# A change to a kernel

A Trainium2 kernel in raw Bass. Each change is traced through the code before it is run; then its result is given, and at the end why.

## The inputs

The reference program's inputs, by name, type and shape:

~~~text
L0_attn_hidden_states: float32 [4, 1024, 128]
L0_attn_Wq: float32 [128, 128]
L0_attn_bq: float32 [128]
L0_attn_Wk: float32 [8, 128]
L0_attn_Wv: float32 [8, 128]
L0_attn_bv: float32 [8]
L0_attn_Wo: float32 [128, 128]
L0_attn_bo: float32 [128]
L0_ffn_w_gate: int32 [384, 128]
L0_ffn_w_up: int32 [384, 128]
L0_ffn_w_down: int32 [128, 384]
L1_attn_Wq: float32 [128, 128]
L1_attn_bq: float32 [128]
L1_attn_Wk: float32 [128, 128]
L1_attn_bk: float32 [128]
L1_attn_Wv: float32 [128, 128]
L1_attn_bv: float32 [128]
L1_attn_Wo: float32 [128, 128]
L1_attn_bo: float32 [128]
L1_attn_beta: float32 [1]
L1_ffn_w_gate: int32 [384, 128]
L1_ffn_w_up: int32 [384, 128]
L1_ffn_w_down: int32 [128, 384]
~~~

## The kernel

This version passes the check below. Parts that the changes do not touch are left out, as marked.

~~~python
import numpy as np
import concourse.bass as bass
from concourse import mybir
from contextlib import ExitStack
F32 = mybir.dt.float32
BF16 = mybir.dt.bfloat16
I32 = mybir.dt.int32
ACT = mybir.ActivationFunctionType
ALU = mybir.AluOpType
AX = mybir.AxisListType
ds = bass.ds
B, T, D = 4, 1024, 128
P = 128
H0, HD = 16, 8
HID, BLK = 384, 3
NT = B * T // P
TPC = 4
CH = TPC * P
NC = B * T // CH
EPS = 1e-5
W_SCALE = float(np.float32(1.0 / 127.0))
Q_SCALE = HD ** -0.5
HG = 2
HPG = H0 // HG
PAIRS = B * HG
UNITS = 2 * PAIRS
KT = T // P
GROUPS = KT * 2
A_STEPS = TPC * HPG
AHEAD = 12
ROWS = 9 * HD
MROWS = 3
ARENA = 44 * CH
W_Q0, W_O0, W_Q1, W_K1, W_V1, W_O1, W_KV0 = range(7)
W_GATE, W_UP, W_DOWN = (7, 16), (10, 19), (13, 22)
NW = 25
def build(nc, x_in, Wq0, bq0, Wk0, Wv0, bv0, Wo0, bo0, wg0, wu0, wd0,
          Wq1, bq1, Wk1, bk1, Wv1, bv1, Wo1, bo1, beta1, wg1, wu1, wd1, out):
    ctx = ExitStack()
    with ctx:
        def sb(name, shape, dt=F32):
            return ctx.enter_context(nc.sbuf_tensor(name, shape, dt))
        def sem(name):
            return ctx.enter_context(nc.semaphore(name))
        q_scr = nc.dram_tensor("q_scr", [3 * HD, PAIRS, HPG, T], BF16, kind="Internal").ap()
        k_scr = nc.dram_tensor("k_scr", [3, B, HG, 32, T], BF16, kind="Internal").ap()
        c_scr = nc.dram_tensor("c_scr", [PAIRS, 2, P, CH], F32, kind="Internal").ap()
        r_scr = nc.dram_tensor("r_scr", [PAIRS, 2, 4, 2, CH], F32, kind="Internal").ap()
        n_scr = nc.dram_tensor("n_scr", [PAIRS, P // HG, T], F32, kind="Internal").ap()
        k_rd = k_scr.rearrange("n b g r t -> n (b g) r t")
        c_rd = c_scr.rearrange("i u (g r) t -> i u g r t", r=32)
        xres = sb("xres", [P, NT, D])
        xnT = sb("xnT", [P, B * T])
        wT = sb("wT", [P, NW, D])
        ident = sb("ident", [P, P])
        ones = sb("ones", [P, CH])
        ones_row = sb("ones_row", [MROWS, T], BF16)
        bo_b = sb("bo_b", [P, 2, D])
        cols = sb("cols", [P, 24])
        bq0c, kvbc, bq1c, bk1c, bv1c = (cols[:, n:n + 1] for n in range(5))
        bq1s, bk1s, be = (cols[:, n:n + 1] for n in range(5, 8))
        q_bias, k_bias = cols[:, 8:9], cols[:, 9:10]
        nq_bias, nk_bias, nbe = (cols[:, n:n + 1] for n in range(10, 13))
        dq_b, dk_b = cols[:, 13:14], cols[:, 14:15]
        stats = sb("stats", [P, NT, 6])
        mv = sb("mv", [P, NT, 2])
        rstd = sb("rstd", [P, NT])
        vare = sb("vare", [P, NT])
        tmp32 = sb("tmp32", [P, NT])
        probs = sb("probs", [P, 2, 4, CH])
        xn = probs[:, :, :, :].rearrange("p a b n -> p (a b n)").rearrange("p (n d) -> p n d", d=D)
        v_st = sb("v_st", [P, 2, KT, 2, 32])
        qa = sb("qa", [P, 2, HPG, CH], BF16)
        ka = sb("ka", [P, 2, T], BF16)
        qb = sb("qb", [P, 2, HPG, CH], BF16)
        kb = sb("kb", [P, 2, T], BF16)
        negmax = sb("negmax", [P, 2, HPG, TPC])
        w_diff = sb("w_diff", [P, 2, D // 2])
        nm_rest = sb("nm_rest", [32, P])
# ... lines 80 to 85 left out
        def carve(buffer, at):
            at = [at]
            def part(words):
                at[0] += words
                assert at[0] <= buffer.shape[-1], (at, buffer.shape)
                return buffer[:, at[0] - words:at[0]]
            return part
# ... lines 93 to 100 left out
        k_parts = part(3 * T // 2).bitcast(BF16).rearrange("p (n t) -> p n t", n=3)
        q_rest = part(2 * CH).rearrange("p (s t) -> p s t", s=2)
        q_parts = part(3 * CH).bitcast(BF16).rearrange("p (s n t) -> p s n t", s=2, n=3)
# ... lines 104 to 110 left out
        def two(n=1):
            return part(2 * n * CH).rearrange("p (s n t) -> p s n t", s=2, n=n)[:, :, 0 if n == 1 else slice(0, n), :]
        hid1, silu1, up1 = two(BLK), two(), two()
        (s_q, s_qn, s_k, s_kn, kv, kvn, c_kv, c_kvn, c_k, c_kn, p1, p2, p3, p4, attn) = (
# ... lines 115 to 121 left out
        ps = ctx.enter_context(nc.psum_tensor("ps", [P, 8, CH], F32))
# ... lines 123 to 126 left out
        wi_loaded = sem("wi_loaded")
        small_loaded = sem("small_loaded")
        stack_zeros = sem("stack_zeros")
        kb_ones = sem("kb_ones")
        wz_ready = sem("wz_ready")
        w_cast = sem("w_cast")
        w_turned = sem("w_turned")
        w_ready = sem("w_ready")
        wdiff_ready = sem("wdiff_ready")
        bq_scaled = sem("bq_scaled")
        bn_step = sem("bn_step")
        x_biased = sem("x_biased")
        stats_step = sem("stats_step")
        std_ready = sem("std_ready")
        xn_ready = sem("xn_ready")
        x_turned = sem("x_turned")
        xnT_ready = sem("xnT_ready")
        kv_proj = sem("kv_proj")
        kvT_ready = sem("kvT_ready")
        k_split = sem("k_split")
        k_done = sem("k_done")
        k_stored = sem("k_stored")
        v_turned = sem("v_turned")
        v_ones = sem("v_ones")
        v_all_ready = sem("v_all_ready")
        q_proj = sem("q_proj")
        q_f32 = sem("q_f32")
        q_step = sem("q_step")
        q_stored = [sem(f"q_stored{n}") for n in range(2)]
        be_step = sem("be_step")
        be_exp = sem("be_exp")
        a_in = [sem(f"a_in{n}") for n in range(2)]
        b_in = [sem(f"b_in{n}") for n in range(2)]
        m_in = [sem(f"m_in{n}") for n in range(2)]
        a_scores = sem("a_scores")
        max_taken = sem("max_taken")
        negmax_turned = sem("negmax_turned")
        nm_step = sem("nm_step")
        b_scores = sem("b_scores")
        exp_done = sem("exp_done")
        pv_done = sem("pv_done")
        ctx_taken = sem("ctx_taken")
        ctx_stored = [sem(f"ctx_stored{n}") for n in range(2)]
        sums_in = sem("sums_in")
# ... lines 171 to 200 left out
        def wait(eng, s, count):
            if not isinstance(count, int) or count > 0:
                eng.wait_ge(s, count)
        def address(eng, *aps):
            for ap in aps:
                if not isinstance(ap.offset, int):
                    eng.compute_val(ap.offset * mybir.dt.size(ap.dtype))
        def pairs(eng, body, first, last):
            for i in range(first):
                body(i)
            with eng.Fori(first, PAIRS - last) as i:
                body(i)
            for i in range(PAIRS - last, PAIRS):
                body(i)
        def batches(eng, body):
            body(0)
            with eng.Fori(1, B - 1) as b:
                body(b)
            body(B - 1)
        def is_first(b):
            return isinstance(b, int) and b == 0
        def is_last(b):
            return isinstance(b, int) and b == B - 1
        def is_last_pair(i):
            return isinstance(i, int) and i == PAIRS - 1
        def b_bank(i, g, k):
            if is_last_pair(i) and (g > A_OVER or g == A_OVER and k >= 2):
                return (4, 5, 0, 1)[k]
            return 4 + k % 2
        @block.sync
        def _(sp):
            for c in range(NC):
                sp.dma_start(xres[:, c * TPC:(c + 1) * TPC, :],
                             x_in.rearrange("b t d -> (b t) d")[c * CH:(c + 1) * CH, :]
                             .rearrange("(n p) d -> p n d", p=P)).then_inc(x_loaded[c], 16)
            sp.wait_ge(k_done, 1)
            for p in range(3):
                for g in range(HG):
                    sp.dma_start(k_scr[p, :, g, :, :], k_parts[:, p, :]).then_inc(k_stored, 16)
            def store_q(c):
                b, tc = divmod(c, 2)
                sp.wait_ge(q_step, 4 * c + 4)
                for p in range(3):
                    dst = bass.AP(tensor=q_scr.tensor,
                                  offset=(p * HD * PAIRS + b * HG) * HPG * T + tc * CH,
                                  ap=[[T, H0], [PAIRS * HPG * T, HD], [1, CH]])
                    sp.dma_start(dst, q_parts[:, tc, p, :]).then_inc(q_stored[tc], 16)
            store_q(0)
            store_q(1)
            sp.wait_ge(k_stored, 16 * 3 * HG)
            for tc in range(2):
                sp.wait_ge(q_stored[tc], 48)
            def stacks(q_dst, k_dst, i, par):
                q_src = q_scr[:, ds(i, 1), :, par * CH:(par + 1) * CH].squeeze(1)
                moves = [(q_dst[24 * n:24 * n + 24, par, :, :], q_src) for n in range(3)]
                for n in range(3):
                    src = k_rd[n, ds(i, 1), 0:HD, :].squeeze(0).unsqueeze(0).broadcast_to([3, HD, T])
                    moves.append((k_dst[24 * n:24 * n + 24, par, :], src))
                address(sp, *(src for _, src in moves))
                return moves
            def load_a(i, par):
                u = 2 * i + par
                moves = stacks(qa, ka, i, par)
                wait(sp, a_scores, A_STEPS * (u - 1))
                for dst, src in moves:
                    sp.dma_start(dst, src).then_inc(a_in[par], 16)
            def load_b(i, par):
                u = 2 * i + par
                moves = stacks(qb, kb, i, par)
                moves.append((v_st[:, par, :, :, :].rearrange("p k s c -> p (k s c)"),
                              v_all[:, ds(i, 1), :, :, :].rearrange("p i k s c -> p (i k s c)")))
                wait(sp, pv_done, GROUPS * (u - 1))
                for dst, src in moves:
                    sp.dma_start(dst, src).then_inc(b_in[par], 16)
            def load_m(i, par):
                u = 2 * i + par
                sp.wait_ge(nm_step, 4 * u + 4)
                for p in range(MROWS):
                    sp.dma_start(qb[ROWS + p:ROWS + p + 1, par, :, :],
                                 nm_parts[:, par, p, :]).then_inc(m_in[par], 16)
            def store_ctx(i, par):
                dst = c_scr[ds(i, 1), par, :, :].squeeze(0)
                address(sp, dst)
                sp.wait_ge(ctx_taken, 2 * i + par + 1)
                sp.dma_start(dst, ctx_raw[:, par, :]).then_inc(ctx_stored[par], 16)
            def load_sums(p):
                src = c_scr[ds(p, 1), :, :, :]
                src = bass.AP(tensor=c_scr.tensor, offset=src.offset + 16 * CH,
                              ap=[[32 * CH, 8], [64, 16], [1, 64]])
                address(sp, src)
                for n in range(2):
                    sp.wait_ge(ctx_stored[n], 16 * (p + 1))
                sp.dma_start(sums[:, :], src).then_inc(sums_in, 16)
            def store_rsum(p):
                dst = r_scr[ds(p, 1)].squeeze(0).rearrange("u g s (a t) -> (u g s a) t", t=64)
                address(sp, dst)
                sp.wait_ge(rsum_ready, p + 1)
                sp.dma_start(dst, rsum[:, :]).then_inc(rsum_stored, 16)
            def load_ctx(p):
                moves = []
                for par in range(2):
                    for s in range(2):
                        rows = slice(32 * s, 32 * s + 32)
                        moves.append((ctx_in[rows, par, :], c_rd[ds(p, 1), par, :, 8 * s:8 * s + 8, :].squeeze(0)))
                        moves.append((rec_in[rows, par, :], r_scr[ds(p, 1), par, :, s, :].squeeze(0).unsqueeze(1)
                                      .broadcast_to([4, HD, CH])))
                address(sp, *(src for _, src in moves))
                sp.wait_ge(rsum_stored, 16 * (p + 1))
                for dst, src in moves:
                    sp.dma_start(dst, src).then_inc(ctx_loaded, 16)
            def store_ctx_n(p):
                dst = n_scr[ds(p, 1)].squeeze(0)
                address(sp, dst)
                sp.wait_ge(ctx_n_ready, p + 1)
                sp.dma_start(dst, ctx_n.rearrange("p u t -> p (u t)")).then_inc(ctx_n_stored, 16)
            sp.wait_ge(kb_ones, 32)
            load_a(0, 0)
            load_a(0, 1)
            sp.wait_ge(v_ones, 3)
            sp.wait_ge(v_all_ready, 8)
            load_b(0, 0)
            for c in range(2, NC):
                store_q(c)
            load_m(0, 0)
            for tc in range(2):
                sp.wait_ge(q_stored[tc], 48 * B)
            load_a(1, 0)
            def load_cn(b):
                src = n_scr[ds(2 * b, 2)].rearrange("i r t -> (i r) t")
                if b == 0:
                    sp.wait_ge(a_scores, A_STEPS * UNITS)
                sp.wait_ge(ctx_n_stored, 16 * min(2 * b + 2, PAIRS))
                wait(sp, proj_done, 2 * b)
                sp.dma_start(cn, src).then_inc(cn_loaded, 16)
            def during(i):
                last = isinstance(i, int) and i + 1 >= PAIRS
                last2 = isinstance(i, int) and i + 2 >= PAIRS
                if not is_first(i):
                    store_ctx(i - 1, 1)
                load_b(i, 1)
                if not is_first(i):
# ... lines 342 to 361 left out
            def store(b, tc):
                dst = out[ds(b, 1), tc * CH:(tc + 1) * CH, :].squeeze(0).rearrange("(n p) d -> p n d", p=P)
                address(sp, dst)
                sp.wait_ge(x_added[1], 2 * b + tc + 1)
                sp.dma_start(dst, result[:, tc, :, :]).then_inc(out_stored[tc], 16)
            load_cn(1)
            store_ctx(PAIRS - 1, 1)
            load_sums(PAIRS - 1)
            store_rsum(PAIRS - 1)
            load_ctx(PAIRS - 1)
            store_ctx_n(PAIRS - 1)
            for b in range(2, B + 2):
                if b < B:
# ... lines 375 to 377 left out
            for tc in range(2):
                sp.wait_ge(out_stored[tc], 16 * B)
        def add_y0(pool, c):
            pool.wait_ge(y_taken, c + 1)
            pool.wait_ge(x_biased, c + 1)
            tiles = xres[:, TPC * c:TPC * (c + 1), :]
            nc.gpsimd.tensor_tensor(tiles, tiles, y_sb[:, c % 2, :].rearrange("p (n d) -> p n d", d=D),
                                    ALU.add).then_inc(x_added[0], 1)
        @block.gpsimd
        def _(pool):
            nc.gpsimd.memset(ident[:, :], 0.0).then_inc(ident_ready, 1)
            nc.gpsimd.memset(ones[:, :], 1.0).then_inc(consts_ready, 1)
            nc.gpsimd.memset(ones_row[:, :], 1.0).then_inc(consts_ready, 1)
            for stack in (qa, ka, qb, kb):
                nc.gpsimd.memset(stack[:].bitcast(F32), 0.0).then_inc(stack_zeros, 1)
            nc.gpsimd.memset(v_all[:, :, :, :, :], 0.0).then_inc(v_ones, 1)
            pool.wait_ge(ident_ready, 1)
            nc.gpsimd.affine_select(out=ident[:, :], in_=ident[:, :], compare_op=ALU.not_equal, fill=1.0,
                                    base=0, pattern=[[-1, P]], channel_multiplier=1).then_inc(ident_ready, 1)
            pool.wait_ge(v_ones, 1)
            for s in range(2):
                nc.gpsimd.memset(v_all[:, :, :, s, 16 + s:17 + s], 1.0).then_inc(v_ones, 1)
            pool.wait_ge(small_loaded, 16 * 15)
            for c in range(NC):
                pool.wait_ge(xn_ready, TPC * (c + 1))
                tiles = xres[:, TPC * c:TPC * (c + 1), :]
                nc.gpsimd.tensor_tensor(tiles, tiles, bo_b[:, 0, :].unsqueeze(1).broadcast_to([P, TPC, D]),
                                        ALU.add).then_inc(x_biased, 1)
            def hidden(layer, c, tc, act_g, up, hid):
                wait(pool, y_done[layer], c - 1)
                for k in range(BLK):
                    n = BLK * c + k
                    slot = (BLK * tc + k) % 2
                    pool.wait_ge(gu_taken[layer], 2 * n + 2)
                    nc.gpsimd.tensor_tensor(hid[:, tc, k, :], act_g[:, slot, :], up[:, slot, :],
                                            ALU.mult).then_inc(h_ready[layer], 1)
            for c in range(NC):
                hidden(0, c, c % 2, silu0, up0, hid0)
                if c:
                    add_y0(pool, c - 1)
            add_y0(pool, NC - 1)
            def normalise(p):
                pool.wait_ge(ctx_loaded, 128 * (p + 1))
                wait(pool, ctx_n_stored, 16 * p)
                nc.gpsimd.tensor_tensor(ctx_n, ctx_in, rec_in, ALU.mult).then_inc(ctx_n_ready, 1)
            normalise(0)
            with pool.Fori(1, PAIRS) as p:
                normalise(p)
            def combine(b, tc):
                c = 2 * b + tc
                n = 6 * c
                pool.wait_ge(scans, 4 * c + 4)
                wait(pool, attn_ready, c - 1)
                for a, (dst, other, runs) in enumerate(((p3, p4, (c_k, c_kn)), (p1, p2, (c_kv, c_kvn)))):
                    for d, q, run in ((dst, s_q, runs[0]), (other, s_qn, runs[1])):
                        nc.gpsimd.tensor_tensor(d[:, tc, :], q[:, tc, :], run[:, tc, :],
                                                ALU.mult).then_inc(pool_step, 1)
                    pool.wait_ge(pool_step, n + 3 * a + 2)
                    nc.gpsimd.tensor_tensor(dst[:, tc, :], dst[:, tc, :], other[:, tc, :],
                                            ALU.add).then_inc(pool_step, 1)
            def mix(b):
                for tc in range(2):
                    hidden(1, 2 * b + tc, tc, silu1, up1, hid1)
                    combine(b, tc)
            batches(pool, mix)
        @block.scalar
        def _(act):
            act.wait_ge(wz_ready, 1)
            for s, w in ((W_Q0, Wq0), (W_O0, Wo0), (W_Q1, Wq1), (W_K1, Wk1), (W_V1, Wv1), (W_O1, Wo1)):
                act.dma_start(w_nat[:, s, :], w).then_inc(w_loaded, 16)
            act.dma_start(w_nat[0:HD, W_KV0, :], Wk0).then_inc(w_loaded, 16)
            act.dma_start(w_nat[HD:2 * HD, W_KV0, :], Wv0).then_inc(w_loaded, 16)
            for n, (g, u, d) in enumerate(((wg0, wu0, wd0), (wg1, wu1, wd1))):
                at = 9 * n
                act.dma_start(w_int[:, at:at + 3, :], g.rearrange("(n p) d -> p n d", p=P)).then_inc(wi_loaded, 16)
                act.dma_start(w_int[:, at + 3:at + 6, :], u.rearrange("(n p) d -> p n d", p=P)).then_inc(wi_loaded, 16)
                act.dma_start(w_int[:, at + 6:at + 9, :], d.rearrange("p (n d) -> p n d", d=D)).then_inc(wi_loaded, 16)
            def col(v):
                return v.rearrange("(d a) -> d a", a=1)
            act.dma_start(bq0c, col(bq0)).then_inc(small_loaded, 16)
            for b in range(B):
                act.dma_start(cols[32 * b + HD:32 * b + 2 * HD, 1:2], col(bv0)).then_inc(small_loaded, 16)
            act.dma_start(bq1c, col(bq1)).then_inc(small_loaded, 16)
            act.dma_start(bk1c, col(bk1)).then_inc(small_loaded, 16)
            act.dma_start(bv1c, col(bv1)).then_inc(small_loaded, 16)
            for n, v in ((5, bq1), (6, bk1)):
                for j in range(2):
                    with nc.allow_non_contiguous_dma(reason="64 single elements"):
                        act.dma_start(cols[j:P:2, n:n + 1], col(v)[1 - j:P:2, :]).then_inc(small_loaded, 16)
            act.dma_start(be, beta1.partition_broadcast(P)).then_inc(small_loaded, 16)
            act.dma_start(bo_b[:, 0, :], bo0.partition_broadcast(P)).then_inc(small_loaded, 16)
            act.dma_start(bo_b[:, 1, :], bo1.partition_broadcast(P)).then_inc(small_loaded, 16)
            act.wait_ge(consts_ready, 2)
            act.wait_ge(stack_zeros, 4)
            for par in range(2):
                act.dma_start(kb[ROWS:ROWS + MROWS, par, :], ones_row[:, :]).then_inc(kb_ones, 16)
            act.wait_ge(stats_step, 2 * NT + 1)
            nc.scalar.activation(rstd[:, :], vare[:, :], ACT.Sqrt).then_inc(std_ready, 1)
            for g in range((NW + 3) // 4):
                n = min(4, NW - 4 * g)
                act.wait_ge(w_turned, g + 1)
                nc.scalar.copy(wT[:, 4 * g:4 * g + n, :], ps[:, g % 2, 0:n * D].rearrange("p (n d) -> p n d", d=D)
                               ).then_inc(w_ready, 1)
            for c in range(NC):
                act.wait_ge(x_turned, c + 1)
                nc.scalar.copy(xnT[:, c * CH:(c + 1) * CH], ps[:, 2 + c % 2, :]).then_inc(xnT_ready, 1)
            act.wait_ge(small_loaded, 16 * 15)
            for h in range(2):
                act.wait_ge(kv_proj, h + 1)
                nc.scalar.activation(kvT[:, h * CH:(h + 1) * CH], ps[:, 6 + h, :], ACT.Identity,
                                     bias=kvbc).then_inc(kvT_ready, 1)
            act.wait_ge(bq_scaled, 1)
            for c in range(NC):
                act.wait_ge(q_proj, c + 1)
                nc.scalar.activation(qf[:, c, :], ps[:, c % 4, :], ACT.Identity, bias=bq0c,
                                     scale=Q_SCALE).then_inc(q_f32, 1)
            def silu_and_up(layer, c, tc, banks, act_g, up):
                for k in range(BLK):
                    n = BLK * c + k
                    slot = (BLK * tc + k) % 2
                    wait(act, h_ready[layer], n - 1)
                    for r in range(2):
                        act.wait_ge(gu_done[layer], 2 * n + r + 1)
                        src = ps[:, banks[(2 * (BLK * tc + k) + r) % 3], :]
                        if r == 0:
                            nc.scalar.activation(act_g[:, slot, :], src, ACT.Silu).then_inc(gu_taken[layer], 1)
                        else:
                            nc.scalar.copy(up[:, slot, :], src).then_inc(gu_taken[layer], 1)
            def take_y0(c):
                act.wait_ge(y_done[0], c + 1)
                wait(act, x_added[0], c - 1)
                nc.scalar.copy(y_sb[:, c % 2, :], ps[:, 6, :]).then_inc(y_taken, 1)
# ... lines 510 to 513 left out
            take_y0(NC - 1)
            nc.scalar.activation(be, be, ACT.Exp).then_inc(be_exp, 1)
            def std1(b):
                act.wait_ge(ln_step, LN_STEPS * b + bt + 1)
                nc.scalar.activation(rstd[:, 0:bt], vare[:, 0:bt], ACT.Sqrt).then_inc(std1_ready, 1)
            def take_xnT1(b):
                for n in range(2):
                    act.wait_ge(x1_turned, 2 * b + n + 1)
                    nc.scalar.copy(xnT[:, n * CH:(n + 1) * CH], ps[:, 3 - n, :]).then_inc(xnT1_ready, 1)
            def take_ctx(i, par):
                u = 2 * i + par
                act.wait_ge(pv_done, GROUPS * (u + 1))
                wait(act, ctx_stored[par], 16 * i)
                nc.scalar.copy(ctx_raw[:, par, :], ps[:, 6 + par, :]).then_inc(ctx_taken, 1)
# ... lines 528 to 545 left out
            def mix(b):
                for tc in range(2):
# ... lines 548 to 550 left out
                    nc.scalar.activation(s_q[:, tc, :], ps[:, 0, :], ACT.Sigmoid, bias=q_bias,
                                         scale=be).then_inc(sig_ready, 1)
                    nc.scalar.activation(s_qn[:, tc, :], ps[:, 0, :], ACT.Sigmoid, bias=nq_bias,
                                         scale=nbe).then_inc(sig_ready, 1)
                    act.wait_ge(qk1_done, 2 * c + 2)
                    wait(act, scans, 4 * (c - 1))
                    nc.scalar.activation(s_k[:, tc, :], ps[:, 1, :], ACT.Sigmoid, bias=k_bias,
                                         scale=be).then_inc(sig_ready, 1)
                    nc.scalar.activation(s_kn[:, tc, :], ps[:, 1, :], ACT.Sigmoid, bias=nk_bias,
                                         scale=nbe).then_inc(sig_ready, 1)
# ... lines 561 to 567 left out
        def _(dve):
            nc.vector.memset(w_nat[:, W_KV0, :], 0.0)
            nc.vector.memset(cols[:, :], 0.0).then_inc(wz_ready, 1)
            def invert_std(r, v, t, s, n):
                nc.vector.reciprocal(r, r).then_inc(s, 1)
                dve.wait_ge(s, n + 1)
                nc.vector.tensor_tensor(t, r, r, ALU.mult).then_inc(s, 1)
                dve.wait_ge(s, n + 2)
                nc.vector.scalar_tensor_tensor(out=t, in0=t, scalar=-0.5, in1=v, op0=ALU.mult,
                                               op1=ALU.mult).then_inc(s, 1)
                dve.wait_ge(s, n + 3)
                nc.vector.scalar_tensor_tensor(out=r, in0=t, scalar=1.5, in1=r, op0=ALU.add,
                                               op1=ALU.mult).then_inc(s, 1)
                dve.wait_ge(s, n + 4)
            for t in range(NT):
                if t % TPC == 0:
                    dve.wait_ge(x_loaded[t // TPC], 16)
                nc.vector.bn_stats(stats[:, t, :], xres[:, t, :]).then_inc(stats_step, 1)
            for t in range(NT):
                dve.wait_ge(stats_step, NT)
                nc.vector.bn_aggr(mv[:, t, :], stats[:, t, :]).then_inc(stats_step, 1)
            dve.wait_ge(stats_step, 2 * NT)
            nc.vector.tensor_scalar(vare[:, :], mv[:, :, 1], EPS, None, ALU.add).then_inc(stats_step, 1)
            dve.wait_ge(wi_loaded, 16 * 6)
            nc.vector.tensor_scalar(w_nat[:, 7:NW, :], w_int[:, :, :], W_SCALE, None, ALU.mult).then_inc(w_cast, 1)
            dve.wait_ge(std_ready, 1)
            invert_std(rstd[:, :], vare[:, :], tmp32[:, :], stats_step, 2 * NT + 1)
            for t in range(NT):
                nc.vector.tensor_scalar(xn[:, t, :], xres[:, t, :], mv[:, t, 0:1], rstd[:, t:t + 1],
                                        ALU.subtract, ALU.mult).then_inc(xn_ready, 1)
            dve.wait_ge(small_loaded, 16 * 15)
            nc.vector.tensor_scalar(bq0c, bq0c, Q_SCALE, None, ALU.mult).then_inc(bq_scaled, 1)
            for n, s in enumerate((W_Q1, W_K1)):
                dve.wait_ge(w_ready, 1)
                v = wT[:, s, :].rearrange("p (h e) -> p h e", e=2)
                t = w_diff[:, n, :]
                nc.vector.tensor_tensor(t, v[:, :, 0], v[:, :, 1], ALU.subtract).then_inc(wdiff_ready, 1)
                dve.wait_ge(wdiff_ready, 3 * n + 1)
                nc.vector.tensor_copy(v[:, :, 0], t).then_inc(wdiff_ready, 1)
                nc.vector.tensor_scalar(v[:, :, 1], t, -1.0, None, ALU.mult).then_inc(wdiff_ready, 1)
            dve.wait_ge(kvT_ready, 2)
            nc.vector.tensor_copy(k_parts[:, 0, :], kvT[:, :]).then_inc(k_split, 1)
            dve.wait_ge(k_split, 1)
            nc.vector.tensor_tensor(k_rest[:, :], kvT[:, :], k_parts[:, 0, :], ALU.subtract).then_inc(k_split, 1)
            dve.wait_ge(k_split, 2)
            nc.vector.tensor_copy(k_parts[:, 1, :], k_rest[:, :]).then_inc(k_split, 1)
            dve.wait_ge(k_split, 3)
            nc.vector.tensor_tensor(k_parts[:, 2, :], k_rest[:, :], k_parts[:, 1, :], ALU.subtract).then_inc(k_done, 1)
            def split_q(c):
                s = c % 2
                dve.wait_ge(q_f32, c + 1)
                wait(dve, q_stored[s], 48 * (c // 2))
                nc.vector.tensor_copy(q_parts[:, s, 0, :], qf[:, c, :]).then_inc(q_step, 1)
                dve.wait_ge(q_step, 4 * c + 1)
                nc.vector.tensor_tensor(q_rest[:, s, :], qf[:, c, :], q_parts[:, s, 0, :],
                                        ALU.subtract).then_inc(q_step, 1)
                dve.wait_ge(q_step, 4 * c + 2)
                nc.vector.tensor_copy(q_parts[:, s, 1, :], q_rest[:, s, :]).then_inc(q_step, 1)
                dve.wait_ge(q_step, 4 * c + 3)
                nc.vector.tensor_tensor(q_parts[:, s, 2, :], q_rest[:, s, :], q_parts[:, s, 1, :],
                                        ALU.subtract).then_inc(q_step, 1)
            split_q(0)
            split_q(1)
            dve.wait_ge(v_ones, 3)
            for h in range(2):
                dve.wait_ge(v_turned, h + 1)
                src = ps[:, 6 + h, :].rearrange("p (k b c) -> p b k c", b=B, c=32)[:, :, :, HD:2 * HD]
                for s in range(2):
                    for g in range(HG):
                        nc.vector.tensor_copy(v_all[:, g:PAIRS:HG, 4 * h:4 * h + 4, s, HD * s:HD * s + HD],
                                              src).then_inc(v_all_ready, 1)
            def max_step(a, pos):
                par, s = divmod(pos, A_STEPS)
                tt, h = divmod(s, HPG)
                dve.wait_ge(a_scores, a + 1)
                slot = 2 * (pos % 2)
                nc.vector.tensor_reduce(negmax[:, par, h, tt:tt + 1], ps[:, slot:slot + 2, :], AX.XY,
                                        ALU.max, negate=True).then_inc(max_taken, 1)
            def split_max(i, par, step):
                u = 2 * i + par
                src = ps[0:32, 6 + par, 0:P]
                parts = nm_parts[:, par, :, :]
                if step == 0:
                    wait(dve, m_in[par], 48 * i)
                    dve.wait_ge(negmax_turned, u + 1)
                    nc.vector.tensor_copy(parts[:, 0, :], src).then_inc(nm_step, 1)
                    return
                dve.wait_ge(nm_step, 4 * u + step)
                if step == 1:
                    nc.vector.tensor_tensor(nm_rest[:, :], src, parts[:, 0, :], ALU.subtract).then_inc(nm_step, 1)
                if step == 2:
                    nc.vector.tensor_copy(parts[:, 1, :], nm_rest[:, :]).then_inc(nm_step, 1)
# ... lines 660 to 668 left out
            def invert_sums(p):
                dve.wait_ge(sums_in, 16 * (p + 1))
                wait(dve, rsum_stored, 16 * p)
                nc.vector.reciprocal(rsum[:, :], sums[:, :]).then_inc(rsum_ready, 1)
            def maxima(i):
                for g in range(2 * GROUPS):
                    for r in range(2):
                        x = START_A + 2 * g + r
                        a = 2 * A_STEPS * i + x
                        if not (isinstance(a, int) and a >= UNITS * A_STEPS):
                            max_step(a, x % (2 * A_STEPS))
                        par, step = divmod(2 * (g - TURN_MAX) + r, 2 * GROUPS)
                        if 0 <= step < 4 and not (par and is_last_pair(i)):
                            split_max(i + par, 1 - par, step)
                    if g == 9 and not is_first(i):
                        invert_sums(i - 1)
            pairs(dve, maxima, 1, 1)
            dve.wait_ge(be_exp, 1)
            nc.vector.tensor_tensor(dq_b, bq1c, bq1s, ALU.subtract).then_inc(be_step, 1)
            nc.vector.tensor_tensor(dk_b, bk1c, bk1s, ALU.subtract).then_inc(be_step, 1)
            dve.wait_ge(be_step, 2)
            nc.vector.tensor_tensor(q_bias, dq_b, be, ALU.mult).then_inc(be_step, 1)
            nc.vector.tensor_tensor(k_bias, dk_b, be, ALU.mult).then_inc(be_step, 1)
            nc.vector.tensor_scalar(nbe, be, -1.0, None, ALU.mult).then_inc(be_step, 1)
            dve.wait_ge(be_step, 4)
            nc.vector.tensor_scalar(nq_bias, q_bias, -1.0, None, ALU.mult).then_inc(be_step, 1)
            nc.vector.tensor_scalar(nk_bias, k_bias, -1.0, None, ALU.mult).then_inc(be_step, 1)
            def add_proj(b, n):
                if n == 0:
                    wait(dve, xn1_ready, bt * b)
                    wait(dve, x1_biased, 2 * b)
                dve.wait_ge(proj_done, 2 * b + n + 1)
                nc.vector.tensor_tensor(x1[:, TPC * n:TPC * n + TPC, :], xres[:, ds(bt * b + TPC * n, TPC), :],
                                        ps[:, 3, :].rearrange("p (n d) -> p n d", d=D),
                                        ALU.add).then_inc(proj_added, 1)
            def statistics(b):
# ... lines 705 to 714 left out
                dve.wait_ge(ln_step, LN_STEPS * b + bt)
                nc.vector.tensor_scalar(vare[:, 0:bt], mv1[:, :, 1], EPS, None, ALU.add).then_inc(ln_step, 1)
            def normalise(b):
                dve.wait_ge(std1_ready, b + 1)
                invert_std(rstd[:, 0:bt], vare[:, 0:bt], tmp32[:, 0:bt], ln_step, LN_STEPS * b + bt + 1)
                wait(dve, x1_turned, 2 * b)
                for t in range(bt):
                    nc.vector.tensor_scalar(xn1[:, t, :], x1[:, t, :], mv1[:, t, 0:1], rstd[:, t:t + 1],
                                            ALU.subtract, ALU.mult).then_inc(xn1_ready, 1)
# ... lines 724 to 738 left out
            def divide(b, tc):
                c = 2 * b + tc
                dve.wait_ge(pool_step, 6 * c + 3)
                nc.vector.reciprocal(p4[:, tc, :], p3[:, tc, :]).then_inc(rden_ready, 1)
                dve.wait_ge(pool_step, 6 * c + 6)
                wait(dve, y_done[1], c - 1)
                dve.wait_ge(rden_ready, c + 1)
                nc.vector.tensor_tensor(attn[:, tc, :], p1[:, tc, :], p4[:, tc, :], ALU.mult).then_inc(attn_ready, 1)
            def add_y1(tc, b):
                wait(dve, out_stored[tc], 16 * b)
                dve.wait_ge(x1_biased, 2 * b + 2)
                dve.wait_ge(y_done[1], 2 * b + tc + 1)
                nc.vector.tensor_tensor(result[:, tc, :, :], xres[:, ds(bt * b + TPC * tc, TPC), :],
                                        ps[:, 7, :].rearrange("p (n d) -> p n d", d=D),
                                        ALU.add).then_inc(x_added[1], 1)
# ... lines 754 to 779 left out
        def _(pe):
            def turn(dst, src):
                return nc.tensor.transpose(dst, src, ident[:, :])
            pe.wait_ge(ident_ready, 2)
            pe.wait_ge(w_loaded, 16 * 8)
            pe.wait_ge(wz_ready, 1)
            for g in range((NW + 3) // 4):
                if g == 1:
# ... lines 788 to 816 left out
            def gate_or_up(layer, n, at, bank, rhs):
                k, r = at // 2 % BLK, at % 2
                wait(pe, gu_taken[layer], n - 2)
                nc.tensor.matmul(ps[:, bank, :], wT[:, (W_GATE, W_UP)[r][layer] + k, :], rhs,
                                 start=True, stop=True).then_inc(gu_done[layer], 1)
# ... lines 822 to 839 left out
            def project_ctx(b, n):
                if n == 0:
                    pe.wait_ge(cn_loaded, 16 * (b + 1))
                    wait(pe, xnT1_ready, 2 * b)
                else:
                    pe.wait_ge(proj_added, 2 * b + 1)
                for t in range(TPC):
                    last = nc.tensor.matmul(ps[:, 3, t * D:(t + 1) * D],
                                            cn[:, n * CH + t * P:n * CH + (t + 1) * P], wT[:, W_O0, :],
                                            start=True, stop=True)
                last.then_inc(proj_done, 1)
            def turn_xn1(b, n):
                pe.wait_ge(xn1_ready, bt * b + TPC * (n + 1))
                if n == 0:
                    pe.wait_ge(proj_added, 2 * b + 2)
                else:
                    wait(pe, kv_ready, 4 * b)
                for t in range(TPC):
                    last = turn(ps[:, 3 - n, t * P:(t + 1) * P], xn1[:, n * TPC + t, :])
                last.then_inc(x1_turned, 1)
            def a_step(a, pos, loads):
                par, s = divmod(pos, A_STEPS)
                tt, h = divmod(s, HPG)
                if s == 0:
                    pe.wait_ge(a_in[par], A_LOADS * (loads + 1))
                wait(pe, max_taken, a - 1)
                for half in range(2):
                    last = nc.tensor.matmul(ps[:, 2 * (pos % 2) + half, :], qa[:, par, h, tt * P:(tt + 1) * P],
                                            ka[:, par, half * CH:(half + 1) * CH], start=True, stop=True)
                last.then_inc(a_scores, 1)
            def turn_max(i, par):
                u = 2 * i + par
                pe.wait_ge(max_taken, A_STEPS * (u + 1))
                if is_first(u):
                    pe.wait_ge(y_taken, NC)
                wait(pe, ctx_taken, u - 1)
                turn(ps[0:32, 6 + par, 0:P], negmax[:, par, :, :].rearrange("p h t -> p (h t)")
                     ).then_inc(negmax_turned, 1)
            def b_pair(i, g, k2):
# ... lines 879 to 881 left out
                if u_g == 0 and k2 == 0:
                    pe.wait_ge(b_in[par], B_LOADS * (i + 1))
                    pe.wait_ge(m_in[par], 48 * (i + 1))
                for j in range(2):
                    k = 2 * k2 + j
                    if is_last_pair(i) and (g > A_OVER or g == A_OVER and k2 == 1):
                        if g == A_OVER and j == 0:
                            pe.wait_ge(max_taken, A_STEPS * UNITS)
                        else:
                            wait(pe, exp_done, 4 * n + k - 3)
# ... lines 892 to 896 left out
            def pv(i, g):
                n = 2 * GROUPS * i + g
                par, u_g = divmod(g, GROUPS)
                kt, slot = divmod(u_g, 2)
                pe.wait_ge(exp_done, 4 * n + 4)
                if u_g == 0:
                    pe.wait_ge(nm_step, 4 * (2 * i + par) + 4)
                for q in range(4):
                    last = nc.tensor.matmul(ps[32 * q:32 * q + 32, 6 + par, :], v_st[:, par, kt, slot, :],
                                            probs[:, g % 2, q, :], start=(u_g == 0), stop=(u_g == GROUPS - 1))
                last.then_inc(pv_done, 1)
# ... lines 908 to 948 left out
            def qkv(b, tc):
                c = 2 * b + tc
                rhs = xnT[:, tc * CH:(tc + 1) * CH]
                if tc == 0:
                    pe.wait_ge(xnT1_ready, 2 * b + 2)
                if not is_first(c):
                    pe.wait_ge(sig_ready, 4 * c - 2)
                nc.tensor.matmul(ps[:, 0, :], wT[:, W_Q1, :], rhs, start=True, stop=True).then_inc(qk1_done, 1)
                wait(pe, sig_ready, 4 * c)
                nc.tensor.matmul(ps[:, 1, :], wT[:, W_K1, :], rhs, start=True, stop=True).then_inc(qk1_done, 1)
                wait(pe, kv_ready, 2 * c)
                nc.tensor.matmul(ps[:, 2, :], wT[:, W_V1, :], rhs, start=True, stop=True).then_inc(v1_done, 1)
            def gates_and_ups(b, tc):
                for r in range(2 * BLK):
                    at = 2 * BLK * tc + r
                    gate_or_up(1, 4 * BLK * b + at, at, GU1_BANKS[at % 3], xnT[:, tc * CH:(tc + 1) * CH])
            def project(b, tc):
                c = 2 * b + tc
                pe.wait_ge(h_ready[1], BLK * (c + 1))
                pe.wait_ge(attn_ready, c + 1)
                wait(pe, x_added[1], c)
                for n in range(TPC):
                    dst = ps[:, 7, n * D:(n + 1) * D]
                    for k in range(BLK):
                        nc.tensor.matmul(dst, hid1[:, tc, k, n * P:(n + 1) * P], wT[:, W_DOWN[1] + k, :],
                                         start=(k == 0), stop=False)
                    last = nc.tensor.matmul(dst, attn[:, tc, n * P:(n + 1) * P], wT[:, W_O1, :],
                                            start=False, stop=True)
                last.then_inc(y_done[1], 1)
            pe.wait_ge(ctx_taken, UNITS)
            pe.wait_ge(wdiff_ready, 6)
            def mix(b):
# ... lines 981 to 983 left out
                if not is_first(b):
                    project(b - 1, 0)
                gates_and_ups(b, 0)
                if not is_last(b):
                    project_ctx(b + 1, 1)
                qkv(b, 1)
                if not is_first(b):
                    project(b - 1, 1)
                gates_and_ups(b, 1)
                if not is_last(b):
                    for n in range(2):
                        turn_xn1(b + 1, n)
            batches(pe, mix)
            for tc in range(2):
                project(B - 1, tc)
A_LOADS, B_LOADS = 16 * 6, 16 * 7
TURN_MAX_FIRST = A_STEPS + 2
START_A = A_STEPS + AHEAD
PIECES_STEPS = 32
PIECES_FIRST = 20
GU0_BANKS, GU1_BANKS = (4, 5, 7), (4, 5, 6)
TURN_MAX = 11
A_OVER = 11
PROJECT_AT, STD_AT, TURN_AT = 13, 17, 21
LN_STEPS = 2 * TPC + 1 + 4
_INS = ['L0_attn_hidden_states', 'L0_attn_Wq', 'L0_attn_bq', 'L0_attn_Wk', 'L0_attn_Wv', 'L0_attn_bv',
        'L0_attn_Wo', 'L0_attn_bo', 'L0_ffn_w_gate', 'L0_ffn_w_up', 'L0_ffn_w_down', 'L1_attn_Wq',
        'L1_attn_bq', 'L1_attn_Wk', 'L1_attn_bk', 'L1_attn_Wv', 'L1_attn_bv', 'L1_attn_Wo', 'L1_attn_bo',
        'L1_attn_beta', 'L1_ffn_w_gate', 'L1_ffn_w_up', 'L1_ffn_w_down']
def kernel(**inputs):
    import numpy as _np
# ... lines 1015 to 1019 left out
    for name in _INS:
        a = _np.ascontiguousarray(inputs[name])
        arrays[f"in_{name}_dram"] = a
        args.append(nc.dram_tensor(f"in_{name}_dram", a.shape, _mybir.dt.from_np(a.dtype), kind="ExternalInput").ap())
    args.append(nc.dram_tensor("out_0_dram", (B, T, D), F32, kind="ExternalOutput").ap())
    build(nc, *args)
    r = _run(nc, [arrays], core_ids=[0])
    return r.results[0]["out_0_dram"]
~~~

## The check

Each version is built for the chip and then run in the instruction-level simulator with its race detector on. The run must end, and the outputs must be finite and agree with the reference within bounds. A version can fail by a data race, a semaphore race, a deadlock, NaN or inf, wrong values, a read of memory that it has not written, or a refusal by the build. The simulator fills memory that was never written with NaN and refuses most reads of bytes that still belong to an earlier tile.

## Change 1, to the kernel above

~~~diff
--- before.py
+++ after.py
@@ -42,12 +42,13 @@
             return ctx.enter_context(nc.sbuf_tensor(name, shape, dt))
         def sem(name):
             return ctx.enter_context(nc.semaphore(name))
-        q_scr = nc.dram_tensor("q_scr", [3 * HD, PAIRS, HPG, T], BF16, kind="Internal").ap()
-        k_scr = nc.dram_tensor("k_scr", [3, B, HG, 32, T], BF16, kind="Internal").ap()
+        q_scr = nc.dram_tensor("q_scr", [HD, 3, UNITS, HPG, CH], BF16, kind="Internal").ap()
+        k_scr = nc.dram_tensor("k_scr", [B, HG, HD, 3, T], BF16, kind="Internal").ap()
         c_scr = nc.dram_tensor("c_scr", [PAIRS, 2, P, CH], F32, kind="Internal").ap()
         r_scr = nc.dram_tensor("r_scr", [PAIRS, 2, 4, 2, CH], F32, kind="Internal").ap()
         n_scr = nc.dram_tensor("n_scr", [PAIRS, P // HG, T], F32, kind="Internal").ap()
-        k_rd = k_scr.rearrange("n b g r t -> n (b g) r t")
+        q_rd = q_scr.rearrange("d m u h t -> d m u (h t)")
+        k_rd = k_scr.rearrange("b g d n t -> (b g) d n t")
         c_rd = c_scr.rearrange("i u (g r) t -> i u g r t", r=32)
         xres = sb("xres", [P, NT, D])
         xnT = sb("xnT", [P, B * T])
@@ -145,14 +146,14 @@
         kvT_ready = sem("kvT_ready")
         k_split = sem("k_split")
         k_done = sem("k_done")
-        k_stored = sem("k_stored")
+        k_stored = [sem(f"k_stored{n}") for n in range(HG)]
         v_turned = sem("v_turned")
         v_ones = sem("v_ones")
         v_all_ready = sem("v_all_ready")
         q_proj = sem("q_proj")
         q_f32 = sem("q_f32")
         q_step = sem("q_step")
-        q_stored = [sem(f"q_stored{n}") for n in range(2)]
+        q_stored = [[sem(f"q_stored{n}_{g}") for g in range(HG)] for n in range(2)]
         be_step = sem("be_step")
         be_exp = sem("be_exp")
         a_in = [sem(f"a_in{n}") for n in range(2)]
@@ -233,31 +234,21 @@
                 sp.dma_start(xres[:, c * TPC:(c + 1) * TPC, :],
                              x_in.rearrange("b t d -> (b t) d")[c * CH:(c + 1) * CH, :]
                              .rearrange("(n p) d -> p n d", p=P)).then_inc(x_loaded[c], 16)
-            sp.wait_ge(k_done, 1)
-            for p in range(3):
-                for g in range(HG):
-                    sp.dma_start(k_scr[p, :, g, :, :], k_parts[:, p, :]).then_inc(k_stored, 16)
-            def store_q(c):
+            def store_k(g):
+                src = k_parts.rearrange("(b r) n t -> b r n t", b=B)[:, 0:HD, :, :]
+                sp.wait_ge(k_done, 1)
+                sp.dma_start(k_scr[:, g, :, :, :], src).then_inc(k_stored[g], 16)
+            def store_q(c, g):
                 b, tc = divmod(c, 2)
+                dst = q_scr[:, :, 2 * (HG * b + g) + tc, :, :].rearrange("d m h t -> h d m t")
+                rows = slice(HPG * HD * g, HPG * HD * (g + 1))
                 sp.wait_ge(q_step, 4 * c + 4)
-                for p in range(3):
-                    dst = bass.AP(tensor=q_scr.tensor,
-                                  offset=(p * HD * PAIRS + b * HG) * HPG * T + tc * CH,
-                                  ap=[[T, H0], [PAIRS * HPG * T, HD], [1, CH]])
-                    sp.dma_start(dst, q_parts[:, tc, p, :]).then_inc(q_stored[tc], 16)
-            store_q(0)
-            store_q(1)
-            sp.wait_ge(k_stored, 16 * 3 * HG)
-            for tc in range(2):
-                sp.wait_ge(q_stored[tc], 48)
+                sp.dma_start(dst, q_parts[rows, tc, :, :]).then_inc(q_stored[tc][g], 16)
             def stacks(q_dst, k_dst, i, par):
-                q_src = q_scr[:, ds(i, 1), :, par * CH:(par + 1) * CH].squeeze(1)
-                moves = [(q_dst[24 * n:24 * n + 24, par, :, :], q_src) for n in range(3)]
-                for n in range(3):
-                    src = k_rd[n, ds(i, 1), 0:HD, :].squeeze(0).unsqueeze(0).broadcast_to([3, HD, T])
-                    moves.append((k_dst[24 * n:24 * n + 24, par, :], src))
-                address(sp, *(src for _, src in moves))
-                return moves
+                q_src = q_rd[:, :, ds(2 * i + par, 1), :].squeeze(2).unsqueeze(1).broadcast_to([HD, 3, 3, HPG * CH])
+                k_src = k_rd[ds(i, 1)].squeeze(0).unsqueeze(2).broadcast_to([HD, 3, 3, T])
+                address(sp, q_src, k_src)
+                return [(q_dst[0:ROWS, par, :, :].rearrange("p h t -> p (h t)"), q_src), (k_dst[0:ROWS, par, :], k_src)]
             def load_a(i, par):
                 u = 2 * i + par
                 moves = stacks(qa, ka, i, par)
@@ -314,16 +305,28 @@
                 sp.wait_ge(ctx_n_ready, p + 1)
                 sp.dma_start(dst, ctx_n.rearrange("p u t -> p (u t)")).then_inc(ctx_n_stored, 16)
             sp.wait_ge(kb_ones, 32)
+            store_k(0)
+            store_q(0, 0)
+            sp.wait_ge(k_stored[0], 16)
+            sp.wait_ge(q_stored[0][0], 16)
             load_a(0, 0)
+            store_q(1, 0)
+            sp.wait_ge(q_stored[1][0], 16)
             load_a(0, 1)
             sp.wait_ge(v_ones, 3)
             sp.wait_ge(v_all_ready, 8)
             load_b(0, 0)
+            store_k(1)
+            for c in range(2):
+                store_q(c, 1)
             for c in range(2, NC):
-                store_q(c)
+                for g in range(HG):
+                    store_q(c, g)
             load_m(0, 0)
+            sp.wait_ge(k_stored[1], 16)
             for tc in range(2):
-                sp.wait_ge(q_stored[tc], 48 * B)
+                for g in range(HG):
+                    sp.wait_ge(q_stored[tc][g], 16 * B)
             load_a(1, 0)
             def load_cn(b):
                 src = n_scr[ds(2 * b, 2)].rearrange("i r t -> (i r) t")
@@ -397,6 +400,21 @@
             pool.wait_ge(v_ones, 1)
             for s in range(2):
                 nc.gpsimd.memset(v_all[:, :, :, s, 16 + s:17 + s], 1.0).then_inc(v_ones, 1)
+            def col(v):
+                return v.rearrange("(d a) -> d a", a=1)
+            pool.dma_start(bq0c, col(bq0)).then_inc(small_loaded, 16)
+            for b in range(B):
+                pool.dma_start(cols[32 * b + HD:32 * b + 2 * HD, 1:2], col(bv0)).then_inc(small_loaded, 16)
+            pool.dma_start(bq1c, col(bq1)).then_inc(small_loaded, 16)
+            pool.dma_start(bk1c, col(bk1)).then_inc(small_loaded, 16)
+            pool.dma_start(bv1c, col(bv1)).then_inc(small_loaded, 16)
+            for n, v in ((5, bq1), (6, bk1)):
+                for j in range(2):
+                    with nc.allow_non_contiguous_dma(reason="64 single elements"):
+                        pool.dma_start(cols[j:P:2, n:n + 1], col(v)[1 - j:P:2, :]).then_inc(small_loaded, 16)
+            pool.dma_start(be, beta1.partition_broadcast(P)).then_inc(small_loaded, 16)
+            pool.dma_start(bo_b[:, 0, :], bo0.partition_broadcast(P)).then_inc(small_loaded, 16)
+            pool.dma_start(bo_b[:, 1, :], bo1.partition_broadcast(P)).then_inc(small_loaded, 16)
             pool.wait_ge(small_loaded, 16 * 15)
             for c in range(NC):
                 pool.wait_ge(xn_ready, TPC * (c + 1))
@@ -452,27 +470,12 @@
                 act.dma_start(w_int[:, at:at + 3, :], g.rearrange("(n p) d -> p n d", p=P)).then_inc(wi_loaded, 16)
                 act.dma_start(w_int[:, at + 3:at + 6, :], u.rearrange("(n p) d -> p n d", p=P)).then_inc(wi_loaded, 16)
                 act.dma_start(w_int[:, at + 6:at + 9, :], d.rearrange("p (n d) -> p n d", d=D)).then_inc(wi_loaded, 16)
-            def col(v):
-                return v.rearrange("(d a) -> d a", a=1)
-            act.dma_start(bq0c, col(bq0)).then_inc(small_loaded, 16)
-            for b in range(B):
-                act.dma_start(cols[32 * b + HD:32 * b + 2 * HD, 1:2], col(bv0)).then_inc(small_loaded, 16)
-            act.dma_start(bq1c, col(bq1)).then_inc(small_loaded, 16)
-            act.dma_start(bk1c, col(bk1)).then_inc(small_loaded, 16)
-            act.dma_start(bv1c, col(bv1)).then_inc(small_loaded, 16)
-            for n, v in ((5, bq1), (6, bk1)):
-                for j in range(2):
-                    with nc.allow_non_contiguous_dma(reason="64 single elements"):
-                        act.dma_start(cols[j:P:2, n:n + 1], col(v)[1 - j:P:2, :]).then_inc(small_loaded, 16)
-            act.dma_start(be, beta1.partition_broadcast(P)).then_inc(small_loaded, 16)
-            act.dma_start(bo_b[:, 0, :], bo0.partition_broadcast(P)).then_inc(small_loaded, 16)
-            act.dma_start(bo_b[:, 1, :], bo1.partition_broadcast(P)).then_inc(small_loaded, 16)
+            act.wait_ge(stats_step, 2 * NT + 1)
+            nc.scalar.activation(rstd[:, :], vare[:, :], ACT.Sqrt).then_inc(std_ready, 1)
             act.wait_ge(consts_ready, 2)
             act.wait_ge(stack_zeros, 4)
             for par in range(2):
                 act.dma_start(kb[ROWS:ROWS + MROWS, par, :], ones_row[:, :]).then_inc(kb_ones, 16)
-            act.wait_ge(stats_step, 2 * NT + 1)
-            nc.scalar.activation(rstd[:, :], vare[:, :], ACT.Sqrt).then_inc(std_ready, 1)
             for g in range((NW + 3) // 4):
                 n = min(4, NW - 4 * g)
                 act.wait_ge(w_turned, g + 1)
@@ -616,7 +619,8 @@
             def split_q(c):
                 s = c % 2
                 dve.wait_ge(q_f32, c + 1)
-                wait(dve, q_stored[s], 48 * (c // 2))
+                for g in range(HG):
+                    wait(dve, q_stored[s][g], 16 * (c // 2))
                 nc.vector.tensor_copy(q_parts[:, s, 0, :], qf[:, c, :]).then_inc(q_step, 1)
                 dve.wait_ge(q_step, 4 * c + 1)
                 nc.vector.tensor_tensor(q_rest[:, s, :], qf[:, c, :], q_parts[:, s, 0, :],
@@ -996,7 +1000,7 @@
             batches(pe, mix)
             for tc in range(2):
                 project(B - 1, tc)
-A_LOADS, B_LOADS = 16 * 6, 16 * 7
+A_LOADS, B_LOADS = 16 * 2, 16 * 3
 TURN_MAX_FIRST = A_STEPS + 2
 START_A = A_STEPS + AHEAD
 PIECES_STEPS = 32
~~~

### Trace

1. Hunks in order.
- `q_scr` becomes `[HD, 3, UNITS, HPG, CH]` and `k_scr` `[B, HG, HD, 3, T]`, with new views `q_rd` and `k_rd`.
- `k_stored` becomes two semaphores and `q_stored` four.
- sync: `store_k(g)` and `store_q(c, g)` are new. `stacks` gives two moves instead of six, and the start-up order changes.
- gpsimd: 15 small loads into `cols` and `bo_b` now sit after the `v_all` memsets.
- scalar: those 15 loads are removed, and the `Sqrt` moves before the `kb_ones` DMAs.
- vector: `split_q` waits on both g semaphores.
- `A_LOADS, B_LOADS` become 32 and 48.

2. Does the new row order still pair every q part with every k part? The q source is [d, m, t], then `unsqueeze(1)`, broadcast to [8, 3, 3, 4096]. Stack row 9d+3a+m holds q part m of dimension d. The k source is [d, n, t], then `unsqueeze(2)`, so row 9d+3a+m holds k part a. Rows 0 to 71 cover all nine pairs for eight dimensions, and 8*9 = 72 = `ROWS`. The ones at rows 72 to 74 are untouched. The contraction sums the same products.

3. Does a q store land where the load reads? The old partition order was h*8+d over 16 heads. `rows` for g is 64g to 64g+63, and dst is [h 8, d 8, m 3, t 512], which matches `q_parts[rows, tc]` as [64, 3, 512]. The unit is 2*(2b+g)+tc. For c=0, g=0 that is unit 0; c=1, g=0 gives 1; c=5 (b=2, tc=1), g=1 gives 11; c=7, g=1 gives 15. The load reads 2*i+par with i = 2b+g. The indices agree.

4. Are the first loads ordered behind their stores? `load_a(0, 0)` reads unit 0 and k pair 0, behind `k_stored[0]` 16 and `q_stored[0][0]` 16. `load_a(0, 1)` reads unit 1, behind `q_stored[1][0]` 16. `load_b(0, 0)` reads unit 0 again. `load_a(1, 0)` needs g=1, and stands behind `k_stored[1]` 16 and all four q semaphores at 16*B = 64, four stores each. Every later load follows on the same queue.

5. Counts. `a_in[par]` gets 2*16 = 32 per load and `b_in[par]` 3*16 = 48, as the constants say. The second load on `a_in[0]` waits for `a_scores` 32, which comes after the tensor engine's wait for 32 there. For `q_stored[0][g]`, `store_q(2, g)` waits for `q_step` 12, and vector's c=2 steps wait for 16 on both g. Increments of different rounds therefore do not mix.

6. Could vector's wait for `q_stored[0][1]` at 16 hang? That store is issued after `load_b(0, 0)`, which needs `v_all_ready` 8. In the printed order those eight copies follow `split_q(1)` directly, and the later `split_q` calls are in lines left out. `store_k` needs `k_done`, which comes before `split_q(0)`. On scalar, the `Sqrt` needs `stats_step` 33, which vector produces from `x_loaded` alone. The `kb_ones` DMAs need only gpsimd memsets. No cycle appears in the printed lines.

7. `store_k` reads `k_parts.rearrange("(b r) n t -> b r n t", b=B)[:, 0:HD, :, :]`. This is an SBUF source whose dim 0 steps 32 partitions and whose dim 1 steps one partition. The Trainium skill's DMA page states that an SBUF-side pattern whose non-leading dim steps whole partitions builds and runs but mis-addresses, since the partition comes from dim 0 only. On the chip, b=0, r=1 would read past the row in partition 0, not partition 1. Whether the simulator follows that or the flat reading is not shown. This is a serious possible fault, coming after `k_done`.

8. Removed and moved block: which waits went with the 15 small loads? On scalar they stood behind `act.wait_ge(wz_ready, 1)`, the first line of that block. Vector raises it with `nc.vector.memset(cols[:, :], 0.0).then_inc(wz_ready, 1)`. Those loads write `cols`: `bq0c`, four slices of column 1, `bq1c`, `bk1c`, `bv1c`, columns 5 and 6, and `be`.

9. What does gpsimd wait for before issuing `pool.dma_start(bq0c, col(bq0))`? Its block has `pool.wait_ge(ident_ready, 1)` and `pool.wait_ge(v_ones, 1)`. Both semaphores are raised by gpsimd's own memsets. No earlier line waits for `wz_ready`, or for anything that vector, scalar or sync raises. The following `pool.wait_ge(small_loaded, 16 * 15)` comes after the DMAs.

10. Is there an indirect order from the other side? Vector's memsets of `w_nat[:, W_KV0, :]` and `cols` are its first two instructions, before any wait, so nothing makes them precede the loads or follow them. The engines run unsynchronised and are ordered only by semaphores. The memset of all 24 columns and the DMA into column 0 write the same bytes with no order between them. Gpsimd's several memsets and the `affine_select` probably take longer, but time is not an edge. If the memset came late, it would also erase biases.

11. The rest of the moved block. The count is 1+4+3+4+1+2 = 15, so 240 is exact, and all waits on `small_loaded` take the full 240. The `bo_b` loads have no earlier writer. No cast is involved. Scalar's weight loads keep their `wz_ready` wait, so `w_nat` is in order.

12. `k_parts` for g=1 is now read later. Whether another arena tenant overlaps it cannot be told with the carving lines left out, so this stays open.

13. Ranking. The lost `wz_ready` order exists on every schedule and is met at the very start, in the first gpsimd loads into `cols`. The partition-stepping source of `store_k` is second, later and dependent on how the simulator addresses it. The expected result is a reported data race on `cols` between the vector memset and the gpsimd DMAs.

Verdict before the run: it fails with a data race (chance of passing: 5 in 100).

### Result

The version was refused by the build.

~~~text
AssertionError: Cannot rearrange SBTensorHandle or PSumTensorHandle across different partitions
  line 1029, in kernel: build(nc, *args)
  line 231, in build: @block.sync
  line 308, in _: store_k(0)
  line 238, in store_k: src = k_parts.rearrange("(b r) n t -> b r n t", b=B)[:, 0:HD, :, :]
~~~

## Trying a fix

Step 7 found it: `store_k(0)`, line 238, is its partition-splitting `rearrange`, which the build refuses "across different partitions". The repair needs one partition slice per b, hence four DMAs and waits of `16 * B`. Steps 8 to 10's lost `wz_ready` order is mended too.

~~~diff
--- before.py
+++ after.py
@@ -236,7 +236,7 @@
                              .rearrange("(n p) d -> p n d", p=P)).then_inc(x_loaded[c], 16)
             def store_k(g):
-                src = k_parts.rearrange("(b r) n t -> b r n t", b=B)[:, 0:HD, :, :]
                 sp.wait_ge(k_done, 1)
-                sp.dma_start(k_scr[:, g, :, :, :], src).then_inc(k_stored[g], 16)
+                for b in range(B):
+                    sp.dma_start(k_scr[b, g, :, :, :], k_parts[32 * b:32 * b + HD, :, :]).then_inc(k_stored[g], 16)
             def store_q(c, g):
                 b, tc = divmod(c, 2)
@@ -308,5 +308,5 @@
             store_k(0)
             store_q(0, 0)
-            sp.wait_ge(k_stored[0], 16)
+            sp.wait_ge(k_stored[0], 16 * B)
             sp.wait_ge(q_stored[0][0], 16)
             load_a(0, 0)
@@ -324,5 +324,5 @@
                     store_q(c, g)
             load_m(0, 0)
-            sp.wait_ge(k_stored[1], 16)
+            sp.wait_ge(k_stored[1], 16 * B)
             for tc in range(2):
                 for g in range(HG):
@@ -403,4 +403,5 @@
             def col(v):
                 return v.rearrange("(d a) -> d a", a=1)
+            pool.wait_ge(wz_ready, 1)
             pool.dma_start(bq0c, col(bq0)).then_inc(small_loaded, 16)
             for b in range(B):
~~~

Each store now slices eight partitions and matches its [8, 3, 1024] destination, so no partition split remains. Both waits count all four increments, 64. The `wz_ready` wait cannot hang, because vector raises it before any wait of its own. The remaining risk is a later refusal: the broadcast sources and the `store_q` destinations have four dimensions, more than the old moves had. An arena overlap in left-out lines is also possible. Chance of passing: 66 in 100.

The patched version was refused by the build.

~~~text
ValueError: Unable to balance aps with more than 3 dims for APs qa and q_scr with shapes [72, 1, 1, 4096] and [8, 3, 3, 4096]; aps [[8192, 72], [1, 1], [1, 1], [1, 4096]] and [[196608, 8], [0, 3], [65536, 3], [1, 4096]]
  line 1030, in kernel: build(nc, *args)
  line 231, in build: @block.sync
  line 312, in _: load_a(0, 0)
  line 257, in load_a: sp.dma_start(dst, src).then_inc(a_in[par], 16)
~~~

### A second try, on top of the first

The first fault is gone: the build now passes `store_k(0)` and `store_q(0, 0)`, and a fault it hid shows in `load_a(0, 0)`. The message gives `q_scr` as [8, 3, 3, 4096] with steps 196608, 0, 65536 and 1. The zero step of the broadcast stands between d and m, so no neighbours merge, and four dimensions remain against three allowed. `k_src`, [8, 3, 3, T], has the same slip with steps 3T, T, 0 and 1 over four dimensions unless d and n merge. A repair must keep all nine pairs with three dimensions each side. Row order 24a+3d+m does so: q repeats 24 merged rows of (d, m) three times. With `k_scr` stored n before d, k repeats each of 24 merged rows of (n, d) three times.

~~~diff
--- before.py
+++ after.py
@@ -44,10 +44,10 @@
             return ctx.enter_context(nc.semaphore(name))
         q_scr = nc.dram_tensor("q_scr", [HD, 3, UNITS, HPG, CH], BF16, kind="Internal").ap()
-        k_scr = nc.dram_tensor("k_scr", [B, HG, HD, 3, T], BF16, kind="Internal").ap()
+        k_scr = nc.dram_tensor("k_scr", [B, HG, 3, HD, T], BF16, kind="Internal").ap()
         c_scr = nc.dram_tensor("c_scr", [PAIRS, 2, P, CH], F32, kind="Internal").ap()
         r_scr = nc.dram_tensor("r_scr", [PAIRS, 2, 4, 2, CH], F32, kind="Internal").ap()
         n_scr = nc.dram_tensor("n_scr", [PAIRS, P // HG, T], F32, kind="Internal").ap()
-        q_rd = q_scr.rearrange("d m u h t -> d m u (h t)")
-        k_rd = k_scr.rearrange("b g d n t -> (b g) d n t")
+        q_rd = q_scr.rearrange("d m u h t -> (d m) u (h t)")
+        k_rd = k_scr.rearrange("b g n d t -> (b g) (n d) t")
         c_rd = c_scr.rearrange("i u (g r) t -> i u g r t", r=32)
         xres = sb("xres", [P, NT, D])
@@ -238,5 +238,6 @@
                 sp.wait_ge(k_done, 1)
                 for b in range(B):
-                    sp.dma_start(k_scr[b, g, :, :, :], k_parts[32 * b:32 * b + HD, :, :]).then_inc(k_stored[g], 16)
+                    dst = k_scr[b, g, :, :, :].rearrange("n d t -> d n t")
+                    sp.dma_start(dst, k_parts[32 * b:32 * b + HD, :, :]).then_inc(k_stored[g], 16)
             def store_q(c, g):
                 b, tc = divmod(c, 2)
@@ -246,6 +247,6 @@
                 sp.dma_start(dst, q_parts[rows, tc, :, :]).then_inc(q_stored[tc][g], 16)
             def stacks(q_dst, k_dst, i, par):
-                q_src = q_rd[:, :, ds(2 * i + par, 1), :].squeeze(2).unsqueeze(1).broadcast_to([HD, 3, 3, HPG * CH])
-                k_src = k_rd[ds(i, 1)].squeeze(0).unsqueeze(2).broadcast_to([HD, 3, 3, T])
+                q_src = q_rd[:, ds(2 * i + par, 1), :].squeeze(1).unsqueeze(0).broadcast_to([3, 3 * HD, HPG * CH])
+                k_src = k_rd[ds(i, 1)].squeeze(0).unsqueeze(1).broadcast_to([3 * HD, 3, T])
                 address(sp, q_src, k_src)
                 return [(q_dst[0:ROWS, par, :, :].rearrange("p h t -> p (h t)"), q_src), (k_dst[0:ROWS, par, :], k_src)]
~~~

Both sources now have three dimensions, [3, 24, 4096] and [24, 3, 1024], each filling 72 rows, like the kernel's earlier broadcast loads. Row 24a+3d+m holds q part m and k part a of dimension d, so values stay paired. Two moves per stack remain, so 32 and 48 still count. The remaining risk lies past the build: an arena overlap or an order in left-out lines that the new start-up sequence breaks. Chance of passing: 77 in 100.

The patched version passed the check.

The run confirms that the patched version builds and passes; it was not run on a chip. The patch cures the fault for the check and keeps two moves per stack, giving up one `store_k` transfer per g for four. No run tested the `wz_ready` wait or the `k_scr` reorder alone. The second try left open whether d and n of `k_src` merge: step 3T is three times T, so they can, leaving three dimensions, and the k order had to change only to match the new q row order.

## Why change 1 failed

The builder's `rearrange` makes no view of an `SBTensorHandle` or `PSumTensorHandle` that splits its partition axis; slicing afterwards comes too late. The rule comes from the message, and the code fits it: the other printed on-chip rearranges keep `p` whole, and the first axis is split only on DRAM tensors. The old store, `k_scr[p, :, g, :, :], k_parts[:, p, :]`, used all 128 partitions and split nothing.

The second fault has its own rule, from the second message: a transfer whose side keeps more than three dimensions may be refused when the two sides are fitted to each other. By the steps in that message, a DRAM dimension of more than one element and a step other than zero can merge into the next where its step equals the next one's step times the next one's count. The four-dimensional destination of `store_q` fits this, since it was accepted and its d and m can merge. The old moves had three dimensions at most.

On a chip. The build refuses this version, so no program exists and nothing reaches a chip.

The trace in hindsight. Step 7 quoted the deciding line but went wrong on its effect. It took from the Trainium skill's DMA page that a view stepping whole partitions in a later dimension "builds and runs", and asked only how the simulator would address it. This rearrange does not build. What was not checked was whether the builder accepts the call.

Step 2 paired the rows rightly but did not count the dimensions of the q source, where the second refusal lay.

Step 13 therefore ranked a race above faults met while the program is still being formed. The finding of steps 8 to 10 is sound by the code: nothing orders the memset of `cols` before gpsimd's loads. The patched version restores that order, and the race itself was not run.

Step 6 miscounts: `NT` is 32, so `2 * NT + 1` is 65, not 33. Its conclusion does not depend on that number.

To carry over. When a change folds several transfers into one, check whether any `rearrange` of an on-chip buffer splits or moves the partition axis, and count the dimensions left on each side after neighbours merge; this builder refuses the first on an `SBTensorHandle` or `PSumTensorHandle`, and may refuse more than three dimensions, before any ordering of engines matters.
